# A change to a kernel

A Trainium2 kernel in raw Bass. Each change is traced through the code before it is run; then its result is given, and at the end why.

## The inputs

From the reference program:

~~~python
kernel_name = 'mk_vit_tower_d1_tok_img4096_r4_4be77d'
~~~

The reference program's inputs, by name, type and shape:

~~~text
x: float32 [64, 64, 64, 2]
L0_tok_A_abslog: float32 [64, 64]
L0_tok_A_phase: float32 [64, 64]
L0_attn_Wqkv: float32 [1024, 1088]
L0_attn_Wo: float32 [1024, 1024]
L0_ffn_A_w: float32 [512, 1024]
L0_ffn_B_w: float32 [1024, 512]
L0_ffn_Wq_w: float32 [16, 1024]
L0_ffn_keys: float32 [64, 16]
~~~

## The kernel

This version passes the check below. Parts that the changes do not touch are left out, as marked.

~~~python
import math
from contextlib import ExitStack
import numpy as np
import concourse.bass as bass
from concourse import mybir
F32 = mybir.dt.float32
F16 = mybir.dt.float16
I32 = mybir.dt.int32
# ... lines 9 to 15 stand in the diff
HEADS, DH = 32, 32
NE, RANK, TOPK, RDIM = 64, 8, 16, 16
BOT = NE * RANK
KT = HID // P
ZT = BOT // P
WO_PARTS = 4
TILES = BATCH * SEQ // P
# ... lines 23 to 25 left out
HALF = 512
NQ, NA, NB = 4, 16, 16
TK = NA + NB + NQ
HC = 4
CHUNKS = SEQ // HC
A_COLS, Q_COLS, B_COLS = slice(0, NA), slice(NA, NA + NQ), slice(NA + NQ, TK)
# ... lines 32 to 52 left out
BANK_OF = {user: bank for bank, users in BANKS.items() for user, _ in users}
# ... lines 54 to 60 left out
def wait(eng, sem, value):
    if isinstance(value, int) and value <= 0:
        return
    eng.wait_ge(sem, value)
# ... lines 65 to 72 left out
def vit_layer(nc, x, abslog, phase, wqkv, wo, aw, bw, wq, keys,
              ident_c, alibi_c, times_c, out):
    ctx = ExitStack()
    with ctx:
        def sb(name, shape, dt=F32):
            return ctx.enter_context(nc.sbuf_tensor(name, shape, dt))
        def sem(name):
            return ctx.enter_context(nc.semaphore(name))
        h_dram = nc.dram_tensor("h_rows", [BATCH * SEQ, HID], F32, kind="Internal").ap()
        QKV = HID + 2 * DH
        wqkv_s = sb("wqkv_s", [P, 2, KT, QKV], F16)
        wa_s = sb("wa_s", [P, 2, KT, BOT], F16)
        wr_s = sb("wr_s", [P, 2, KT, NE], F16)
        wb_s = sb("wb_s", [P, 2, ZT, HID], F16)
        wo_s = sb("wo_s", [P, 2, KT, HID], F16)
        stage = sb("stage", [P, KT * QKV])
        stage_a = wb_s[:, :, :, :].rearrange("p s k n -> p (s k n)").bitcast(F32)
        ident = sb("ident", [P, P])
        scales = sb("scales", [P, 5, 8])
# ... lines 92 to 94 left out
        RW, QW, AW, OW, BW = range(5)
# ... lines 96 to 98 left out
        def take(cols, dt=F32, rows=P):
            at = top[0]
            n = cols if dt == F32 else (cols + 1) // 2
            top[0] += n
            assert top[0] <= ARENA, top[0]
            v = arena[0:rows, at:at + n]
            return v if dt == F32 else v.bitcast(dt)
        al_s, ph_s = take(MODES, rows=SEQ), take(MODES, rows=SEQ)
        xin = [take(HC * 2 * MODES, rows=BATCH) for _ in range(2)]
        aT, phT = take(SEQ), take(SEQ)
        g4 = take(9 * SEQ).rearrange("p (k h) -> p k h", k=9)
        units = take(2 * SEQ).rearrange("p (m h) -> p m h", m=2)
        times = take(2 * TK).rearrange("p (v k) -> p v k", v=2)
        quarter = take(2)
        vtab = [take(SEQ * TK).rearrange("p (h k) -> p h k", k=TK) for _ in range(2)]
        gtab = [take(SEQ * NQ).rearrange("p (h q) -> p h q", q=NQ) for _ in range(2)]
        RW_ = NA * NB
        DW_ = NQ * BATCH
        at_parts = top[0]
# ... lines 118 to 123 stand in the diff
        top[0] = 0
        h_in = take(HID)
        h_res = take(HID)
        h_mid = [take(HID) for _ in range(2)]
        xn1, xn2 = h_in, take(HID)
        x_rows = take(2 * HID, F16)
        x1T = take(2 * HID, F16).rearrange("p (s k t) -> p s k t", s=2, k=KT)
        x2T = take(2 * HID, F16).rearrange("p (s k t) -> p s k t", s=2, k=KT)
        attT = take(2 * HID, F16).rearrange("p (s k t) -> p s k t", s=2, k=KT)
        qT = take(2 * HID, F16).rearrange("p (s g t) -> p s g t", s=2, g=KT)
        z_rows = take(2 * BOT, F16)
        zT = take(2 * BOT, F16).rearrange("p (s k t) -> p s k t", s=2, k=ZT)
        HP = HEADS * SEQ // 2
        p_rows = stage[:, 2 * HP * 2:2 * HP * 3].bitcast(F16).rearrange("t (p s w) -> t p s w", p=2, s=2)
        pT = stage[:, 2 * HP * 3:2 * HP * 4].bitcast(F16).rearrange("w (p s u t) -> w p s u t", p=2, s=2, t=P)
        k_rep = take(4 * DH)
        k_blk = take(2 * 2 * 4 * SEQ, F16).rearrange("p (s b j k) -> p s b j k", s=2, b=2, j=4)
        v_rows = take(2 * 2 * DH)
        v_blk = [take(2 * 2 * 2 * DH, F16).rearrange("p (s w) -> p s w", s=2) for _ in range(2)]
        probs = take(HEADS * SEQ)
        alibi = take(HEADS * SEQ)
        nmax, ssum, srec = take(HEADS), take(HEADS), take(HEADS)
        zg = take(BOT)
        bn = take(24).rearrange("p (l k) -> p l k", l=2)
        mv = take(4).rearrange("p (l k) -> p l k", l=2)
        rs = take(16).rearrange("p (l k) -> p l k", l=2)
        half_neg = take(1)
        r_sc, r_w1, r_w2, r_sel, r_exp, r_gate = (take(NE) for _ in range(6))
        m8a, m8b = take(8), take(8)
# ... lines 153 to 158 stand in the diff
        const_in = sem("const_in")
        tab_in = sem("tab_in")
        x_in = [sem(f"x_in{n}") for n in range(2)]
        k_stored = [sem(f"k_stored{n}") for n in range(2)]
        wqkv_in, wo_in, a_in, b_in = sem("wqkv_in"), sem("wo_in"), sem("a_in"), sem("b_in")
        poles_T = sem("poles_T")
        dve_steps = sem("dve_steps")
        poles_copied = sem("poles_copied")
        exponent_ready = sem("exponent_ready")
# ... lines 168 to 177 left out
        d_parts_ready = sem("d_parts_ready")
        r_ready = sem("r_ready")
        d_ready = sem("d_ready")
# ... lines 181 to 190 stand in the diff
        prep_hi = sem("prep_hi")
        prep_free = sem("prep_free")
# ... lines 193 to 227 left out
        def take_bank(eng, user, i):
            wait(eng, free[BANK_OF[user]], uses_before(user, i))
        def phase1_over(eng):
            eng.wait_ge(krow_ready, SEQ)
            for b in range(2):
                eng.wait_ge(k_stored[b], 64 * CHUNKS // 2)
        def apart(eng):
            eng.sem_inc(passed)
        block = ctx.enter_context(nc.Block())
        @block.sync
        def _(sp):
            for dst, src in ((ident[:, :], ident_c), (al_s, abslog), (ph_s, phase)):
                sp.dma_start(dst, src).then_inc(const_in, 16)
            sp.dma_start(times, times_c).then_inc(tab_in, 16)
            sp.dma_start(keys_s[0:NE, :], keys).then_inc(const_in, 16)
            sp.dma_start(wq_s, wq).then_inc(const_in, 16)
            x_v = x.rearrange("c h n t -> c (h n t)")
            def load_x(n, buf):
                w = HC * 2 * MODES
                sp.dma_start(xin[buf], x_v[:, bass.ds(n * w, w)]).then_inc(x_in[buf], 16)
            load_x(0, 0)
            load_x(1, 1)
            sp.dma_start(stage[:, :].rearrange("p (k n) -> p k n", k=KT),
                         wqkv.rearrange("(k p) n -> p k n", p=P)).then_inc(wqkv_in, 16)
            sp.dma_start(stage_a.rearrange("p (m k) -> p m k", m=ZT),
                         aw.rearrange("(m p) k -> p m k", p=P)).then_inc(a_in, 16)
# ... lines 254 to 267 stand in the diff
                store_k(n - 1, (n - 1) % 2)
            with sp.Fori(3, 3 + KT // 2) as j:
                for b in range(2):
# ... lines 271 to 274 left out
                    sp.dma_start(stage[:, bass.ds((n - 6) * HID, HID)],
                                 wo[bass.ds((n - 6) * P, P), :]).then_inc(wo_in, 16)
# ... lines 277 to 280 left out
            def load(dst, tile, done):
                sp.dma_start(dst, h_dram[bass.ds(tile * P, P), :]).then_inc(done, 16)
# ... lines 283 to 287 left out
            def step(i, odd, on):
# ... lines 289 to 330 left out
                if on("ffn"):
# ... lines 332 to 334 left out
                    apart(sp)
                    sp.dma_start(out[bass.ds((i - 2) * P, P), :], h_mid[odd]).then_inc(out_stored, 16)
# ... lines 337 to 339 left out
        def _(pe):
            eye = ident[:, :]
            pe.wait_ge(const_in, 16 * 5)
            for src, at in ((al_s, 0), (ph_s, 1)):
                for half in range(2):
                    mm = pe.matmul(ps[half * 64:half * 64 + 64, at, 0:SEQ], src, ident[0:SEQ, 0:SEQ],
                                   start=True, stop=True)
            mm.then_inc(poles_T, 1)
            pe.matmul(ps[0:RDIM, 2, 0:NE], keys_s[0:NE, :], ident[0:NE, 0:NE],
                      start=True, stop=True).then_inc(keys_T, 1)
            pe.wait_ge(keys_Ts, 1)
            for k in range(KT):
                mm = pe.matmul(ps[:, 3, k * NE:(k + 1) * NE], wq_s[:, k * P:(k + 1) * P], keysT_s[:, :],
# ... lines 353 to 358 stand in the diff
                apart(pe)
                v = xin[b].rearrange("c (h n t) -> c h t n", h=HC, t=2)
                for t in range(2):
                    for h in range(HC):
                        for half in range(2):
                            mm = pe.matmul(ps[half * 64:half * 64 + 64, b, (t * HC + h) * 64:(t * HC + h + 1) * 64],
                                           v[:, h, t, :], ident[0:BATCH, 0:BATCH], start=True, stop=True)
                mm.then_inc(xT_ready, 1)
# ... lines 367 to 381 stand in the diff
            chunk_turn(3, 1, 1)
            with pe.Fori(1, CHUNKS // 2 - 1) as j:
                for b in range(2):
                    chunk_contract(2 * j + b, b)
                    chunk_turn(2 * j + b + 2, j + 1, b)
# ... lines 387 to 392 stand in the diff
                if n in (0, KT):
                    pe.wait_ge(wscale, w + 1)
                if KT <= n < KT + 4:
                    take_bank(pe, f"s_{n % 4}", 1)
                wait(pe, prep_free, n - 3)
                for m in range(4):
                    mm = pe.transpose(bank[f"sc{n % 4}"][:, m * P:(m + 1) * P],
                                      src[:, 4 * part + m, g * P:(g + 1) * P], eye)
                mm.then_inc(prep_full, 1)
# ... lines 402 to 405 left out
            def product(dst, xt, w, ktiles, cols):
                return product_part(dst, xt, w, ktiles, cols, 0, ktiles)
            def product_part(dst, xt, w, ktiles, cols, k0, k1):
                for k in range(k0, k1):
                    for n, (s, ws) in enumerate(PASSES):
                        mm = pe.matmul(dst, xt[:, s, k, :], w[:, ws, k, cols],
                                       start=(k == 0 and n == 0), stop=(k == ktiles - 1 and n == 2))
                return mm
            def fill(user, i, mm):
                mm.then_inc(full[BANK_OF[user]], 1)
            def q_tiles(user, m0, m1):
                for m in range(m0, m1):
                    for k in range(KT):
                        for n, (s, ws) in enumerate(PASSES):
                            mm = pe.matmul(bank[BANK_OF[user]][:, (m % 4) * P:(m % 4 + 1) * P],
# ... lines 421 to 423 left out
            def scores(i, p):
# ... lines 425 to 430 left out
                for g in range(4):
                    for m, (s, ks) in enumerate(PASSES):
                        for r in range(2):
                            rows = slice(r * 64, (r + 1) * 64)
                            for b in range(2):
                                mm = pe.matmul(bank[f"sc{2 * p + r}"][b * 64:(b + 1) * 64, g * P:(g + 1) * P],
# ... lines 437 to 441 left out
            def attend(i, p, odd):
# ... lines 443 to 445 left out
                take_bank(pe, f"a_{p}", i)
                att = bank[BANK_OF[f"a_{p}"]].rearrange("p (c b t) -> p c b t", c=4, b=2)
                for b in range(2):
                    for m, (s, vs) in enumerate(PASSES):
                        for r in range(2):
                            mm = pe.matmul(att[r * 64:(r + 1) * 64, :, b, :],
# ... lines 452 to 454 left out
                fill(f"a_{p}", i, mm)
            def step(i, odd, on):
                if isinstance(i, int) and i == 0:
                    pe.wait_ge(wqkv_lo, KT)
                    pe.wait_ge(router_lo, 1)
                    pe.wait_ge(blocks_zero, 1)
                preparing = isinstance(i, int) and i == 1
                if on("attn"):
# ... lines 463 to 468 stand in the diff
                        if m == 3:
                            fill("q_0", i, mm)
                        if preparing:
                            prepare(KT + m)
                    wait(pe, keys_copied, i + 1)
                    take_bank(pe, "kT", i)
                    fill("kT", i, pe.transpose(bank["small"][:, 0:P], k_rep, eye))
                    take_bank(pe, "q_1", i)
                    q_tiles("q_1", 4, 6)
                    if preparing:
# ... lines 479 to 481 left out
                if preparing:
# ... lines 483 to 485 left out
                if on("ffn"):
                    wait(pe, x2_turned, 16 * (i - 1))
                    take_bank(pe, "r", i)
# ... lines 489 to 494 stand in the diff
                if on("proj"):
                    attend(i, 0, odd)
                    attend(i, 1, odd)
                if on("ffn"):
                    fill("z", i, product_part(bank["wide0"], x2T, wa_s, KT, slice(0, BOT), 2, KT))
                if on("proj"):
                    if isinstance(i, int) and i == 1:
                        pe.wait_ge(wo_lo, WO_PARTS)
                    emptied(pe, "a_1", i)
                    take_bank(pe, "o_0", i)
                    fill("o_0", i, product(bank["wide1"], attT, wo_s, KT, slice(0, HALF)))
                    take_bank(pe, "o_1", i)
                    fill("o_1", i, product(bank["wide2"], attT, wo_s, KT, slice(HALF, HID)))
                if on("ffn"):
                    wait(pe, z_turned, 16 * (i - 1))
                    take_bank(pe, "f_0", i)
                    fill("f_0", i, product(bank["wide0"], zT, wb_s, ZT, slice(0, HALF)))
                    take_bank(pe, "f_1", i)
                    fill("f_1", i, product(bank["sc3"], zT, wb_s, ZT, slice(HALF, HID)))
            steps(pe, step)
        @block.scalar
        def _(act):
# ... lines 517 to 522 stand in the diff
            act.wait_ge(quarter_set, 2)
            act.wait_ge(turn_ready, 1)
            for v, rows, cols, sign in ((0, im, A_COLS, -1), (0, im, Q_COLS, 1),
                                        (1, re, slice(0, NA + NQ), -1), (1, every, B_COLS, 1)):
                act.activation(vtab[v][rows, :, cols], turn[rows, :, cols], ACT.Sin,
                               scale=sign * TURN).then_inc(sin_done, 1)
            act.wait_ge(turn_ready, 2)
            for v, rows, cols, sign in ((0, re, slice(0, NA + NQ), 1), (0, every, B_COLS, 1),
                                        (1, im, A_COLS, -1), (1, im, Q_COLS, 1)):
                bias = quarter[rows, 0:1] if sign == 1 else quarter[rows, 1:2]
# ... lines 533 to 546 stand in the diff
                chunk(2 + b, 1, b)
                if b == 0:
                    act.wait_ge(wscale, QW + 1)
                for k in range(b * KT // 2, (b + 1) * KT // 2):
                    act.activation(wqkv_s[:, 0, k, :], stage[:, k * QKV:(k + 1) * QKV], cp,
                                   scale=scales[:, QW, 4:5]).then_inc(wqkv_hi, 1)
# ... lines 553 to 555 left out
            def prepare(n):
                w, g, part = PREPS[n]
                act.wait_ge(prep_full, n + 1)
                act.activation(ffn_weight(w)[1][:, 0, g, part * HALF:(part + 1) * HALF], bank[f"sc{n % 4}"], cp,
                               scale=scales[:, w, 4:5]).then_inc(prep_hi, 1)
            def split_wo(m):
                n = KT // WO_PARTS
                act.activation(wo_s[:, 0, m * n:(m + 1) * n, :],
                               stage[:, m * n * HID:(m + 1) * n * HID].rearrange("p (k n) -> p k n", n=HID), cp,
                               scale=scales[:, OW, 4:5]).then_inc(wo_hi, 1)
            act.wait_ge(wscale, AW + 1)
# ... lines 567 to 569 left out
            def hi(user, i, dst, done):
                filled(act, user, i)
                act.activation(dst, bank[BANK_OF[user]], cp).then_inc(done, 1)
            def halves(t, k0, nk):
                return t[:, 0, k0:k0 + nk, :].rearrange("p k t -> p (k t)")
            def step(i, odd, on):
                preparing = isinstance(i, int) and i == 1
                if on("ffn"):
                    wait(act, xn2_ready, i - 1)
                    wait(act, x1_turned, 16 * (min(i + 1, TILES) if isinstance(i, int) else i + 1))
                    act.activation(x_rows[:, 0:HID], xn2, cp).then_inc(x2_hi, 1)
                if on("attn"):
                    filled(act, "kv", i)
                    act.activation(k_rep.rearrange("p (j d) -> p j d", j=4),
                                   bank["small"][:, 0:DH].unsqueeze(1).broadcast_to([P, 4, DH]),
                                   cp).then_inc(keys_copied, 1)
# ... lines 586 to 595 left out
                    if isinstance(i, int) and i == 0:
                        act.wait_ge(wscale, OW + 1)
# ... lines 598 to 606 left out
                    act.activation(v_blk[odd][:, 0, :], v_rows, cp).then_inc(v_hi, 1)
# ... lines 608 to 616 left out
                if on("next"):
# ... lines 618 to 622 left out
                    act.activation(x_rows[:, 0:HID], xn1, cp).then_inc(x1_hi, 1)
# ... lines 624 to 637 left out
                if on("ffn"):
                    emptied(act, "z", i)
                    wait(act, z_turned, 16 * (i - 2))
                    act.activation(z_rows[:, 0:BOT], zg, cp).then_inc(z_hi, 1)
                if on("attn"):
                    exps(1)
                    if isinstance(i, int) and i == 0:
                        act.wait_ge(wo_lo, WO_PARTS)
                    for p in range(2):
                        wait(act, probs_ready, 2 * i + p + 1)
                        wait(act, probs_turned[p], 16 * i)
                        act.activation(p_rows[:, p, 0, :], probs[:, p * HP:(p + 1) * HP], cp).then_inc(probs_hi, 1)
            steps(act, step)
        @block.gpsimd
        def _(pool):
            def link(ins, n):
                ins.then_inc(pool_steps, 1)
# ... lines 655 to 668 stand in the diff
            pool.wait_ge(sin_done, 8)
            pool.tensor_tensor(re, vtab[0][:, :, one], etab[:, :, one], ALU.mult).then_inc(pole_read, 1)
# ... lines 671 to 677 stand in the diff
            link(pool.tensor_tensor(t4, re, phT, ALU.mult), 2)
            pool.tensor_tensor(gre, t0, t1, ALU.add)
            link(pool.tensor_tensor(gim, t3, t4, ALU.subtract), 3)
# ... lines 681 to 683 left out
            def chunk(n, b):
                wait(pool, r_parts_ready, n + 1)
                pool.tensor_tensor(r_full[b], r_full[b], r_term, ALU.add).then_inc(r_ready, 1)
                wait(pool, d_parts_ready, n + 1)
# ... lines 688 to 698 stand in the diff
            pool.memset(half_neg, -0.5).then_inc(blocks_zero, 1)
            pool.wait_ge(blocks_zero, 1)
            def rstd(l, n):
                done, v, base = rsd[l], rs[:, l, :], 6 * (n)
                wait(pool, mv_ready[l], n + 1)
                apart(pool)
# ... lines 705 to 712 left out
                apart(pool)
                pool.tensor_scalar(v[:, 4:5], v[:, 3:4], -0.5, 1.5, ALU.mult, ALU.add).then_inc(done, 1)
                pool.wait_ge(done, base + 5)
                pool.tensor_tensor(v[:, 5:6], v[:, 1:2], v[:, 4:5], ALU.mult).then_inc(done, 1)
# ... lines 717 to 728 stand in the diff
            cnt = [0]
            def link(ins):
                cnt[0] += 1
                ins.then_inc(dve_steps, 1)
                dve.wait_ge(dve_steps, cnt[0])
            def wrap(dst, src, n_):
                link(dve.tensor_scalar(n_, src, 1 / (2 * math.pi), ROUND, ALU.mult, ALU.add))
                link(dve.tensor_scalar(n_, n_, ROUND, None, ALU.subtract))
                link(dve.scalar_tensor_tensor(dst, n_, -TWO_PI_HI, src, ALU.mult, ALU.add))
                link(dve.scalar_tensor_tensor(dst, n_, -TWO_PI_LO, dst, ALU.mult, ALU.add))
            dve.wait_ge(poles_T, 1)
# ... lines 740 to 745 stand in the diff
            link(dve.tensor_scalar(p_hi, p_hi, ROUND_13, None, ALU.subtract))
            for m, power in ((0, NB), (1, NA * NB)):
                link(dve.tensor_scalar(units[:, m, :], p_hi, float(power), None, ALU.mult))
            link(dve.scalar_tensor_tensor(p_lo, p_hi, -TWO_PI_HI, phT, ALU.mult, ALU.add))
            link(dve.scalar_tensor_tensor(p_lo, p_hi, -TWO_PI_LO, p_lo, ALU.mult, ALU.add))
            link(dve.tensor_scalar(p_lo, p_lo, 1 / (2 * math.pi), None, ALU.mult))
            link(dve.tensor_tensor(p_sum, p_hi, p_lo, ALU.add))
            whole = g4[:, 4:6, :]
            link(dve.tensor_scalar(whole, units, ROUND, ROUND, ALU.add, ALU.subtract))
# ... lines 755 to 761 stand in the diff
                                        times[:, 1, cols].unsqueeze(1).broadcast_to([P, SEQ, w]), ALU.mult)
                link(ins)
            link(dve.tensor_scalar(turn_abs, turn, ROUND, ROUND, ALU.add, ALU.subtract))
            dve.tensor_tensor(turn, turn, turn_abs, ALU.subtract).then_inc(turn_ready, 1)
            dve.wait_ge(turn_ready, 1)
            dve.tensor_scalar(turn_abs.bitcast(I32), turn.bitcast(I32), 0x7FFFFFFF, None,
# ... lines 768 to 775 stand in the diff
                link(dve.reciprocal(scales[:, w, 3:4], scales[:, w, 2:3]))
# ... lines 777 to 796 stand in the diff
            tmp = [turn[:, :, v * NQ:(v + 1) * NQ] for v in range(2)]
            dve.tensor_tensor(gtab[0], s1, grb, ALU.mult)
            dve.tensor_tensor(tmp[0], s2, gib, ALU.mult)
            dve.tensor_tensor(gtab[1], s2, grb, ALU.mult)
            link(dve.tensor_tensor(tmp[1], s1, gib, ALU.mult))
# ... lines 802 to 817 stand in the diff
                                             xs.unsqueeze(2).broadcast_to([P, HC, NQ, BATCH]),
                                             gtab[v][:, hs, :].unsqueeze(3).broadcast_to([P, HC, NQ, BATCH]), ALU.mult)
                wait(dve, r_ready, n)
                r_product(r_term, 1)
                wait(dve, k_ready, HC * (n - 1))
                r_product(r_full[b], 0).then_inc(r_parts_ready, 1)
                wait(dve, xT_ready, n + 1)
                d_product(d_full[b], 0)
                wait(dve, d_ready, n)
# ... lines 827 to 837 stand in the diff
                    chunk(2 * j + b, b)
                    wait(dve, wqkv_hi, 2 * j + b - 3)
                    k = bass.ds(2 * j + b - 4, 1)
                    dve.scalar_tensor_tensor(
                        wqkv_s[:, 1, k, :], stage[:, :].rearrange("p (k n) -> p k n", k=KT)[:, k, :],
                        scales[:, QW, 4:5], wqkv_s[:, 0, k, :], ALU.mult, ALU.subtract).then_inc(wqkv_lo, 1)
# ... lines 844 to 846 left out
            dve.wait_ge(a_in, 16)
            weight_max(AW, stage_a)
# ... lines 849 to 855 stand in the diff
                w, g, part = PREPS[n]
                cols, dst = slice(part * HALF, (part + 1) * HALF), ffn_weight(w)[1]
                dve.wait_ge(prep_hi, n + 1)
                dve.scalar_tensor_tensor(dst[:, 1, g, cols], bank[f"sc{n % 4}"], scales[:, w, 4:5],
                                         dst[:, 0, g, cols], ALU.mult, ALU.subtract).then_inc(prep_free, 1)
            for n in range(KT):
                prepare(n)
            link(dve.scalar_tensor_tensor(c_score, inv[QW], SOFT_SCALE, inv[QW], ALU.mult, ALU.mult))
            phase1_over(dve)
            def lo(user, i, t, k0, nk, done, count):
                wait(dve, done, count)
                dve.tensor_tensor(t[:, 1, k0:k0 + nk, :].rearrange("p k t -> p (k t)"), bank[BANK_OF[user]],
                                  t[:, 0, k0:k0 + nk, :].rearrange("p k t -> p (k t)"),
                                  ALU.subtract).then_inc(free[BANK_OF[user]], 1)
            def norm_stats(l, src, n):
                for k in range(2):
                    dve.bn_stats(bn[:, l, 6 * k:6 * k + 6], src[:, k * HALF:(k + 1) * HALF]).then_inc(stats1, 1)
# ... lines 873 to 875 left out
            def normalise(l, src, dst, n, done):
                wait(dve, rsd[l], 6 * (n + 1))
                dve.tensor_scalar(dst, src, mv[:, l, 0:1], rs[:, l, 5:6], ALU.subtract, ALU.mult).then_inc(done, 1)
            def split_wo(m):
# ... lines 880 to 882 left out
                dve.scalar_tensor_tensor(wo_s[:, 1, m * n:(m + 1) * n, :].rearrange("p k n -> p (k n)"),
                                         stage[:, cols], scales[:, OW, 4:5],
                                         wo_s[:, 0, m * n:(m + 1) * n, :].rearrange("p k n -> p (k n)"),
                                         ALU.mult, ALU.subtract).then_inc(wo_lo, 1)
            def step(i, odd, on):
                if on("ffn"):
                    wait(dve, x2_hi, i - 1)
                    dve.tensor_tensor(x_rows[:, HID:2 * HID], xn2, x_rows[:, 0:HID], ALU.subtract).then_inc(x2_lo, 1)
# ... lines 891 to 893 left out
                if on("attn"):
                    lo("q_0", i, qT, 0, 4, q_hi, 2 * i + 1)
                    wait(dve, keys_hi, i + 1)
                    for j in range(4):
                        rows = slice(j * 32, j * 32 + 32)
                        ins = dve.tensor_tensor(k_blk[rows, 1, :, j, :],
# ... lines 900 to 903 left out
                    dve.tensor_tensor(v_blk[odd][:, 1, :], v_rows, v_blk[odd][:, 0, :], ALU.subtract).then_inc(v_lo, 1)
# ... lines 905 to 917 left out
                if on("ffn"):
# ... lines 919 to 921 left out
                    dve.tensor_scalar(r_sc, bank["small"][:, 0:NE], inv[RW], None, ALU.mult).then_inc(free["small"], 1)
# ... lines 923 to 936 left out
                    dve.tensor_scalar(r_exp, r_sc, m8a[:, 0:1], None, ALU.subtract).then_inc(route, 1)
# ... lines 938 to 948 left out
                def row_max(n):
                    emptied(dve, f"s_{2 * n + 1}", i)
                    hh = slice(n * 16, (n + 1) * 16)
                    dve.tensor_reduce(nmax[:, hh], p3[:, hh, :], AX, ALU.max, negate=True).then_inc(max_ready, 1)
# ... lines 953 to 973 left out
                if on("next"):
                    wait(dve, x1_hi, i + 2)
                    dve.tensor_tensor(x_rows[:, HID:2 * HID], xn1, x_rows[:, 0:HID], ALU.subtract).then_inc(x1_lo, 1)
                if on("ffn"):
                    wait(dve, z_hi, i - 1)
                    dve.tensor_tensor(z_rows[:, BOT:2 * BOT], zg, z_rows[:, 0:BOT], ALU.subtract).then_inc(z_lo, 1)
# ... lines 980 to 987 left out
                def low_probs(n):
                    wait(dve, probs_hi, 2 * i + n + 1)
                    dve.tensor_tensor(p_rows[:, n, 1, :], probs[:, n * HP:(n + 1) * HP], p_rows[:, n, 0, :],
                                      ALU.subtract).then_inc(probs_lo, 1)
# ... lines 992 to 1014 left out
                if on("proj"):
                    middle(1)
                    wait(dve, stats2, 2 * i)
                    apart(dve)
# ... lines 1019 to 1023 left out
                if on("ffn"):
                    result(0)
                    result(1)
# ... lines 1027 to 1040 stand in the diff
    base = 2.0 ** (-2.0 ** (-(math.log2(n) - 3)))
    return (base ** np.arange(1, n + 1, dtype=np.float64)).astype(np.float32)
def _constants():
    ident = np.eye(P, dtype=np.float32)
    pos = np.arange(SEQ)
    bias = _slopes(HEADS)[None, :, None] * (pos[None, None, :] - pos[:, None, None]).astype(np.float32)
    bias = np.where(pos[None, None, :] <= pos[:, None, None], bias, np.float32(-1e30)).astype(np.float32)
    alibi = np.concatenate([bias, bias]).reshape(P, HEADS * SEQ)
    powers = np.zeros((2, TK), np.float32)
    for cols, unit in ((A_COLS, NB), (Q_COLS, NA * NB), (B_COLS, 1)):
        powers[1, cols] = np.arange(cols.stop - cols.start)
        powers[0, cols] = unit * powers[1, cols]
    times = np.ascontiguousarray(np.broadcast_to(powers.reshape(-1), (P, 2 * TK)))
    return {"ident": ident, "alibi": alibi, "times": times}
# ... lines 1055 to 1069 left out
~~~

## The check

Each version is built for the chip and then run in the instruction-level simulator with its race detector on. The run must end, and the outputs must be finite and agree with the reference within bounds. A version can fail by a data race, a semaphore race, a deadlock, NaN or inf, wrong values, a read of memory that it has not written, or a refusal by the build. The simulator fills memory that was never written with NaN and refuses most reads of bytes that still belong to an earlier tile.

## Change 1, to the kernel above

~~~diff
--- before.py
+++ after.py
@@ -9,7 +9,6 @@
 ALU = mybir.AluOpType
 ACT = mybir.ActivationFunctionType
 AX = mybir.AxisListType.X
-RMAX = bass.bass_isa.ReduceOp.max
 P = 128
 BATCH, SEQ, HID = 64, 64, 1024
 MODES = 64
@@ -118,6 +117,7 @@
         r_full, d_full = ([take(HC * RW_) for _ in range(2)] for _ in range(2))
         r_term, d_term = take(HC * RW_), take(HC * DW_)
         krow = [take(HC * HALF) for _ in range(2)]
+        router = take(KT * NE)
         wq_s = krow[1][0:RDIM, 0:HID]
         top[0] = at_parts
         turn, turn_abs, etab = (take(SEQ * TK).rearrange("p (h k) -> p h k", k=TK) for _ in range(3))
@@ -153,6 +153,8 @@
         r_one = take(4)
         ps = ctx.enter_context(nc.psum_tensor("ps", [P, 8, HALF], F32))
         bank = {name: ps[:, n, :] for n, name in enumerate(BANKS)}
+        k_bank = [ps[:, 2 + e, :] for e in range(2)]
+        alpha = [ps[:, 4 + 2 * v:6 + 2 * v, :].rearrange("p b (h k) -> p (b h) k", k=NA) for v in range(2)]
         full = {b: sem(f"{b}_full") for b in BANKS}
         free = {b: sem(f"{b}_free") for b in BANKS}
         passed = sem("passed")
@@ -181,10 +183,11 @@
         k_ready = sem("k_ready")
         krow_ready = sem("krow_ready")
         wmax = sem("wmax")
-        wmax_all = sem("wmax_all")
+        wmax_spread = sem("wmax_spread")
         wscale = sem("wscale")
         wqkv_hi, wqkv_lo = sem("wqkv_hi"), sem("wqkv_lo")
         wo_hi, wo_lo = sem("wo_hi"), sem("wo_lo")
+        router_out = sem("router_out")
         router_filled, router_hi, router_lo = sem("router_filled"), sem("router_hi"), sem("router_lo")
         pool_steps = sem("pool_steps")
         prep_full = sem("prep_full")
@@ -254,14 +257,14 @@
             def next_x(n, b):
                 wait(sp, xT_ready, n + 1)
                 load_x(n + 2, b)
-            k_v = h_dram.rearrange("(c h) (qh ql r) -> ql c h qh r", h=SEQ, ql=2, r=RW_)
+            k_v = h_dram.rearrange("(c h) t -> h c t", h=SEQ)
             def store_k(n, b):
-                wait(sp, krow_ready, HC * (n + 1))
-                src = krow[b].rearrange("p (h q r) -> p h q r", h=HC, q=2)
-                for ql in range(2):
-                    for qh in range(2):
-                        sp.dma_start(k_v[ql, :, bass.ds(n * HC, HC), qh, :],
-                                     src[ql * BATCH:(ql + 1) * BATCH, :, qh, :]).then_inc(k_stored[b], 16)
+                for s in range(2):
+                    wait(sp, krow_ready, HC * n + 2 * s + 2)
+                    for j in range(2):
+                        apart(sp)
+                        sp.dma_start(k_v[bass.ds(n * HC + 2 * s + j, 1)].rearrange("h c t -> (h c) t"),
+                                     krow[b][j * BATCH:(j + 1) * BATCH, s * HID:(s + 1) * HID]).then_inc(k_stored[b], 16)
             next_x(0, 0)
             for n in range(1, 6):
                 next_x(n, n % 2)
@@ -353,6 +356,9 @@
                                start=True, stop=True)
             mm.then_inc(router_filled, 1)
             pe.wait_ge(poles_copied, 2)
+            def spread_max(w, to):
+                pe.wait_ge(wmax, w + 1)
+                pe.matmul(to, scales[:, w, 0:1].broadcast_to([P, P]), eye, start=True, stop=True).then_inc(wmax_spread, 1)
             def chunk_turn(n, j, b):
                 pe.wait_ge(x_in[b], 16 * (j + 1))
                 wait(pe, d_parts_ready, n - 1)
@@ -367,15 +373,22 @@
             def chunk_contract(n, b):
                 wait(pe, r_ready, n + 1)
                 wait(pe, d_ready, n + 1)
-                for h in range(HC):
-                    wait(pe, krow_ready, HC * (n - 1) + h + 1)
-                    for q in range(2):
-                        mm = pe.matmul(ps[:, 4 + h, q * RW_:(q + 1) * RW_],
-                                       d_full[b][:, h * DW_ + q * P:h * DW_ + (q + 1) * P],
-                                       r_full[b][:, h * RW_:(h + 1) * RW_], start=True, stop=True)
-                    mm.then_inc(k_ready, 1)
+                for s in range(2):
+                    for e in range(2):
+                        wait(pe, krow_ready, HC * n + 2 * s + e - 1)
+                        for q in (2 * e, 2 * e + 1):
+                            for j in range(2):
+                                h = 2 * s + j
+                                mm = pe.matmul(k_bank[e][j * 64:(j + 1) * 64, (q % 2) * RW_:(q % 2 + 1) * RW_],
+                                               d_full[b][:, h * DW_ + q * BATCH:h * DW_ + (q + 1) * BATCH],
+                                               r_full[b][:, h * RW_:(h + 1) * RW_], start=True, stop=True)
+                        mm.then_inc(k_ready, 1)
             for b in range(2):
                 chunk_turn(b, 0, b)
+            spread_max(RW, ps[:, 2, 0:P])
+            spread_max(QW, ps[:, 2, P:2 * P])
+            pe.wait_ge(wscale, QW + 1)
+            pe.wait_ge(router_out, 1)
             chunk_contract(0, 0)
             chunk_turn(2, 1, 0)
             chunk_contract(1, 1)
@@ -387,6 +400,7 @@
             for b in range(2):
                 chunk_contract(CHUNKS - 2 + b, b)
             pe.wait_ge(krow_ready, SEQ)
+            spread_max(AW, bank["sc3"][:, 0:P])
             def prepare(n):
                 w, g, part = PREPS[n]
                 src, _ = ffn_weight(w)
@@ -463,6 +477,11 @@
                     wait(pe, x1_turned, 16 * (i + 1))
                     take_bank(pe, "kv", i)
                     fill("kv", i, product(bank["small"][:, 0:2 * DH], x1T, wqkv_s, KT, slice(HID, QKV)))
+                    if isinstance(i, int) and i == 0:
+                        spread_max(OW, bank["sc3"][:, 0:P])
+                    if preparing:
+                        take_bank(pe, "s_3", i)
+                        spread_max(BW, bank["sc3"][:, 0:P])
                     take_bank(pe, "q_0", i)
                     for m in range(4):
                         mm = q_tiles("q_0", m, m + 1)
@@ -489,6 +508,8 @@
                     fill("r", i, product(bank["small"][:, 0:NE], x2T, wr_s, KT, slice(0, NE)))
                     take_bank(pe, "z", i)
                     product_part(bank["wide0"], x2T, wa_s, KT, slice(0, BOT), 0, 2)
+                if isinstance(i, int) and i == 0:
+                    pe.wait_ge(wscale, OW + 1)
                 if on("attn"):
                     scores(i, 0)
                     scores(i, 1)
@@ -517,6 +538,8 @@
             cp = ACT.Copy
             act.wait_ge(keys_T, 1)
             act.activation(keysT_s[:, :], ps[0:RDIM, 2, 0:NE], cp).then_inc(keys_Ts, 1)
+            act.wait_ge(router_filled, 1)
+            act.activation(router, ps[:, 3, :], cp).then_inc(router_out, 1)
             act.wait_ge(exponent_ready, 1)
             act.activation(etab, etab, ACT.Exp).then_inc(exp_done, 1)
             re, im, every = slice(0, MODES), slice(MODES, P), slice(0, P)
@@ -533,14 +556,14 @@
                 act.activation(vtab[v][rows, :, cols], turn_abs[rows, :, cols], ACT.Sin, bias=bias,
                                scale=-sign * TURN).then_inc(sin_done, 1)
             act.wait_ge(wscale, RW + 1)
-            act.activation(wr_s[:, 0, :, :].rearrange("p k e -> p (k e)"), ps[:, 3, :], cp,
+            act.activation(wr_s[:, 0, :, :].rearrange("p k e -> p (k e)"), router, cp,
                            scale=scales[:, RW, 4:5]).then_inc(router_hi, 1)
             def chunk(n, j, b):
                 if not isinstance(j, int) or j > 0:
                     act.wait_ge(k_stored[b], 64 * j)
-                for h in range(HC):
-                    wait(act, k_ready, HC * n + h + 1)
-                    act.activation(krow[b][:, h * HALF:(h + 1) * HALF], ps[:, 4 + h, :], cp).then_inc(krow_ready, 1)
+                for u in range(HC):
+                    wait(act, k_ready, HC * n + u + 1)
+                    act.activation(krow[b][:, u * HALF:(u + 1) * HALF], k_bank[u % 2], cp).then_inc(krow_ready, 1)
             for b in range(2):
                 chunk(b, 0, b)
             for b in range(2):
@@ -655,14 +678,6 @@
                 pool.wait_ge(pool_steps, n)
             pool.memset(quarter[:, 0:1], math.pi / 2).then_inc(quarter_set, 1)
             pool.memset(quarter[:, 1:2], -math.pi / 2).then_inc(quarter_set, 1)
-            pool.wait_ge(poles_copied, 2)
-            pool.wait_ge(tab_in, 16)
-            pool.tensor_tensor(etab, aT.unsqueeze(2).broadcast_to([P, SEQ, TK]),
-                               times[:, 0, :].unsqueeze(1).broadcast_to([P, SEQ, TK]),
-                               ALU.mult).then_inc(exponent_ready, 1)
-            def scale_of_all(w):
-                pool.wait_ge(wmax, w + 1)
-                pool.partition_all_reduce(scales[:, w, 1:2], scales[:, w, 0:1], P, RMAX).then_inc(wmax_all, 1)
             re, im, t2, t0, t1, t3, t4, gre, gim = (g4[:, k, :] for k in range(9))
             one = NA + NQ + 1
             pool.wait_ge(exp_done, 1)
@@ -671,7 +686,6 @@
             pool.tensor_tensor(im, vtab[1][:, :, one], etab[:, :, one], ALU.mult).then_inc(pole_read, 1)
             pool.wait_ge(pole_read, 2)
             link(pool.tensor_scalar(re, re, -1.0, None, ALU.add), 1)
-            scale_of_all(RW)
             pool.tensor_tensor(t0, re, aT, ALU.mult)
             pool.tensor_tensor(t1, im, phT, ALU.mult)
             pool.tensor_tensor(t3, im, aT, ALU.mult)
@@ -688,11 +702,9 @@
                 pool.tensor_tensor(d_full[b], d_full[b], d_term, ALU.add).then_inc(d_ready, 1)
             for b in range(2):
                 chunk(b, b)
-            scale_of_all(QW)
             with pool.Fori(1, CHUNKS // 2) as j:
                 for b in range(2):
                     chunk(2 * j + b, b)
-            scale_of_all(AW)
             phase1_over(pool)
             link(pool.memset(k_blk, 0.0), 4)
             link(pool.memset(v_rows, 0.0), 5)
@@ -717,12 +729,8 @@
             def step(i, odd, on):
                 if on("next"):
                     rstd(0, i + 1)
-                if isinstance(i, int) and i == -1:
-                    scale_of_all(OW)
                 if on("proj"):
                     rstd(1, i - 1)
-                if isinstance(i, int) and i == 0:
-                    scale_of_all(BW)
             steps(pool, step)
         @block.vector
         def _(dve):
@@ -740,6 +748,10 @@
             dve.tensor_copy(aT, ps[:, 0, 0:SEQ]).then_inc(poles_copied, 1)
             dve.tensor_copy(phT, ps[:, 1, 0:SEQ]).then_inc(poles_copied, 1)
             dve.wait_ge(poles_copied, 2)
+            dve.wait_ge(tab_in, 16)
+            dve.tensor_tensor(etab, aT.unsqueeze(2).broadcast_to([P, SEQ, TK]),
+                              times[:, 0, :].unsqueeze(1).broadcast_to([P, SEQ, TK]),
+                              ALU.mult).then_inc(exponent_ready, 1)
             wrap(phT, phT, g4[:, 3, :])
             p_hi, p_lo, p_sum, p_tmp = (g4[:, k, :] for k in range(4))
             link(dve.tensor_scalar(p_hi, phT, 1 / (2 * math.pi), ROUND_13, ALU.mult, ALU.add))
@@ -755,7 +767,6 @@
             link(dve.tensor_tensor(units, units, whole, ALU.subtract))
             for m, power in ((0, NB), (1, NA * NB)):
                 link(dve.scalar_tensor_tensor(units[:, m, :], p_lo, float(power), units[:, m, :], ALU.mult, ALU.add))
-            dve.wait_ge(tab_in, 16)
             for unit, cols in ((units[:, 0, :], A_COLS), (units[:, 1, :], Q_COLS), (p_sum, B_COLS)):
                 w = cols.stop - cols.start
                 ins = dve.tensor_tensor(turn[:, :, cols], unit.unsqueeze(2).broadcast_to([P, SEQ, w]),
@@ -768,8 +779,9 @@
                               ALU.bitwise_and).then_inc(turn_ready, 1)
             def weight_max(w, view):
                 dve.tensor_reduce(scales[:, w, 0:1], view, AX, ALU.max, apply_absolute_value=True).then_inc(wmax, 1)
-            def weight_scale(w):
-                dve.wait_ge(wmax_all, w + 1)
+            def weight_scale(w, spread):
+                dve.wait_ge(wmax_spread, w + 1)
+                link(dve.tensor_reduce(scales[:, w, 1:2], spread, AX, ALU.max))
                 link(dve.tensor_scalar(scales[:, w, 1:2], scales[:, w, 1:2], 1e-30, None, ALU.max))
                 link(dve.tensor_scalar(scales[:, w, 2:3].bitcast(I32), scales[:, w, 1:2].bitcast(I32),
                                        0x7F800000, None, ALU.bitwise_and))
@@ -777,20 +789,22 @@
                 link(dve.tensor_scalar(scales[:, w, 5:6], scales[:, w, 2:3], 0.125, None, ALU.mult))
                 dve.tensor_scalar(scales[:, w, 4:5], scales[:, w, 3:4], 8.0, None, ALU.mult).then_inc(wscale, 1)
                 dve.wait_ge(wscale, w + 1)
-            dve.wait_ge(wqkv_in, 16)
-            wqkv_cut = KT // 2 * QKV
-            dve.tensor_reduce(scales[:, QW, 1:2], stage[:, 0:wqkv_cut], AX, ALU.max, apply_absolute_value=True)
-            dve.wait_ge(router_filled, 1)
-            weight_max(RW, ps[:, 3, :])
+            dve.wait_ge(router_out, 1)
+            weight_max(RW, router)
             den, t0 = g4[:, 2, :], units[:, 0, :]
             link(dve.scalar_tensor_tensor(den, aT, 0.5, aT, ALU.mult, ALU.mult))
             link(dve.scalar_tensor_tensor(t0, phT, 0.5, phT, ALU.mult, ALU.mult))
             link(dve.tensor_tensor(t0, den, t0, ALU.add))
             dve.reciprocal(den, t0).then_inc(poles_inverse, 1)
+            dve.wait_ge(wqkv_in, 16)
+            weight_max(QW, stage[:, :])
             dve.wait_ge(pole_read, 2)
-            link(dve.tensor_tensor(vtab[0], vtab[0], etab, ALU.mult))
-            weight_scale(RW)
-            link(dve.tensor_tensor(vtab[1], vtab[1], etab, ALU.mult))
+            rest = slice(NA, TK)
+            for v in range(2):
+                dve.tensor_tensor(alpha[v], vtab[v][:, :, A_COLS], etab[:, :, A_COLS], ALU.mult)
+                link(dve.tensor_tensor(vtab[v][:, :, rest], vtab[v][:, :, rest], etab[:, :, rest], ALU.mult))
+            weight_scale(RW, ps[:, 2, 0:P])
+            weight_scale(QW, ps[:, 2, P:2 * P])
             dve.wait_ge(g_ready, 2)
             s1, s2 = (vtab[v][:, :, Q_COLS] for v in range(2))
             grb, gib = (g4[:, k, :].unsqueeze(2).broadcast_to([P, SEQ, NQ]) for k in (7, 8))
@@ -802,16 +816,12 @@
             dve.tensor_tensor(gtab[0], gtab[0], tmp[0], ALU.add).then_inc(tabs_ready, 1)
             dve.tensor_tensor(gtab[1], gtab[1], tmp[1], ALU.subtract).then_inc(tabs_ready, 1)
             dve.wait_ge(tabs_ready, 2)
-            dve.wait_ge(router_hi, 1)
-            dve.scalar_tensor_tensor(wr_s[:, 1, :, :].rearrange("p k e -> p (k e)"), ps[:, 3, :], scales[:, RW, 4:5],
-                                     wr_s[:, 0, :, :].rearrange("p k e -> p (k e)"),
-                                     ALU.mult, ALU.subtract).then_inc(router_lo, 1)
             def chunk(n, b):
                 hs = bass.ds(n * HC, HC)
                 def r_product(dst, v):
-                    alpha = vtab[v][:, hs, A_COLS].unsqueeze(3).broadcast_to([P, HC, NA, NB])
-                    beta = vtab[v][:, hs, B_COLS].unsqueeze(2).broadcast_to([P, HC, NA, NB])
-                    return dve.tensor_tensor(dst.rearrange("p (h a b) -> p h a b", h=HC, a=NA), alpha, beta, ALU.mult)
+                    a = alpha[v][:, hs, :].unsqueeze(3).broadcast_to([P, HC, NA, NB])
+                    b = vtab[v][:, hs, B_COLS].unsqueeze(2).broadcast_to([P, HC, NA, NB])
+                    return dve.tensor_tensor(dst.rearrange("p (h a b) -> p h a b", h=HC, a=NA), a, b, ALU.mult)
                 def d_product(dst, v):
                     xs = ps[:, b, v * HC * 64:(v + 1) * HC * 64].rearrange("p (h c) -> p h c", h=HC)
                     return dve.tensor_tensor(dst.rearrange("p (h q c) -> p h q c", h=HC, q=NQ),
@@ -827,11 +837,11 @@
                 d_product(d_term, 1).then_inc(d_parts_ready, 1)
             for b in range(2):
                 chunk(b, b)
-            link(dve.tensor_reduce(scales[:, QW, 2:3], stage[:, wqkv_cut:KT * QKV], AX, ALU.max,
-                                   apply_absolute_value=True))
-            dve.tensor_tensor(scales[:, QW, 0:1], scales[:, QW, 1:2], scales[:, QW, 2:3], ALU.max).then_inc(wmax, 1)
+            dve.wait_ge(router_hi, 1)
+            dve.scalar_tensor_tensor(wr_s[:, 1, :, :].rearrange("p k e -> p (k e)"), router, scales[:, RW, 4:5],
+                                     wr_s[:, 0, :, :].rearrange("p k e -> p (k e)"),
+                                     ALU.mult, ALU.subtract).then_inc(router_lo, 1)
             chunk(2, 0)
-            weight_scale(QW)
             chunk(3, 1)
             with dve.Fori(2, 2 + KT // 2) as j:
                 for b in range(2):
@@ -849,7 +859,7 @@
             dve.wait_ge(wo_in, 16 * KT)
             wo_cut = KT // 4 * HID
             dve.tensor_reduce(scales[:, OW, 1:2], stage[:, 0:wo_cut], AX, ALU.max, apply_absolute_value=True)
-            weight_scale(AW)
+            weight_scale(AW, bank["sc3"][:, 0:P])
             inv = [scales[:, w, 5:6] for w in range(5)]
             c_score, c_proj, c_ffn = (consts[:, k:k + 1] for k in range(3))
             def prepare(n):
@@ -1027,14 +1037,14 @@
                 if isinstance(i, int) and i == 0:
                     dve.wait_ge(b_in, 16)
                     weight_max(BW, stage[:, 0:ZT * HID])
-                    weight_scale(BW)
+                    weight_scale(BW, bank["sc3"][:, 0:P])
                     link(dve.scalar_tensor_tensor(c_ffn, inv[AW], FFN_SCALE, inv[BW], ALU.mult, ALU.mult))
                 if isinstance(i, int) and i == -1:
                     link(dve.tensor_reduce(scales[:, OW, 2:3], stage[:, wo_cut:KT * HID], AX, ALU.max,
                                            apply_absolute_value=True))
                     dve.tensor_tensor(scales[:, OW, 0:1], scales[:, OW, 1:2], scales[:, OW, 2:3],
                                       ALU.max).then_inc(wmax, 1)
-                    weight_scale(OW)
+                    weight_scale(OW, bank["sc3"][:, 0:P])
                     link(dve.tensor_tensor(c_proj, inv[QW], inv[OW], ALU.mult))
             steps(dve, step)
 def _slopes(n):
~~~

### Trace

1. The hunks, in order.
- `RMAX` goes.
- `router = take(KT * NE)` adds 512 arena words.
- `k_bank` names PSUM banks 2 and 3; `alpha` names banks 4-5 and 6-7.
- `wmax_all` becomes `wmax_spread`; `router_out` is new.
- SP stores whole rows, two heads per pair of units.
- PE gains `spread_max` (bank 2, later sc3). `chunk_contract` now makes four units over two banks.
- ACT copies the router product out of bank 3 and reads `k_bank[u % 2]`.
- Pool loses the `etab` product and all five all-reduces.
- DVE makes `etab`, writes `alpha` to PSUM, takes both early maxima before chunk 0, and reduces the spread rows.
- `router_lo` moves after chunks 0 and 1.

2. Space. The words before `at_parts` are 128 + 1024 + 128 + 576 + 128 + 72 + 2 + 4608 + 512 = 7178. After it stand r_full 2048, d_full 2048, r_term 1024, d_term 1024, krow 4096 and router 512, which is 10752. The sum is 17930 words. The second layout comes to about 17440. `ARENA` is on a left-out line, so the assert cannot be checked. In bytes, the layout's words are 71720 and the printed weights and stage are 137216. With about 1 KiB of small tensors this is near 210,000 of about 212,800 usable, so SBUF itself can hold it.

3. Aliases of `router`. It lies at 10240..10752 past `at_parts`, while `turn`, `turn_abs` and `etab` end at 6912 and `wq_s` lies in krow[1] (8192..10240). The phase-2 tiles above it are written after `phase1_over`, which needs `krow_ready` 64. Its last readers are ACT's `router_hi` and DVE's `router_lo`, both before chunk 2's products on DVE. `krow_ready` 64 needs those products, so reuse is ordered.

4. Router path. PE fills bank 3 and increments `router_filled`. ACT waits for 1, copies all 512 columns and increments `router_out`. DVE waits on that before `weight_max(RW, router)`. PE waits `router_out` before contraction 0 writes bank 3. The later reads use the SBUF copy.

5. Spread arithmetic. The matmul gives out[m, n] = sum over k of scales[k] * eye[k, n] = scales[n], so each output row holds all 128 maxima. The free-axis max of it is the all-partition max. Operands are SBUF, the output is fp32 in PSUM, 128 columns. DVE's RW and QW maxima are written before `wmax` 1 and 2. Counts over the kernel are RW 1, QW 2, AW 3, OW 4, BW 5, the same order in DVE's program, PE's program and `wscale`.

6. Bank 2. The keys' transpose there is read by ACT before `keys_Ts`, on which PE has waited. Contraction 0 follows `pe.wait_ge(wscale, QW + 1)`, so both spread reads are over. Question: can the QW matmul meet DVE's read of the RW columns? DVE waits only `wmax_spread` 1 for that read, and the QW matmul is gated by `wmax` 2 alone. No semaphore orders them. Bytes differ (0:128 against 128:256), the bank and quadrants are the same, and the Trainium skill's PSUM page says that simultaneous access to one bank × quadrant collides whatever the bytes. By time, PE is let go at `wmax` 2, while DVE still has `pole_read`, two alpha products of 1024 elements and two of 1280 before the read. An overlap needs PE delayed by several microseconds, for example by `x_in` for the first turns. This stays an open hazard but an unlikely overlap.

7. Contraction units. With U = 4n + 2s + e, PE waits `krow_ready` for U - 1, which covers unit U - 2, the last user of bank 2 + e. For n = 0 the values are -1, 0, 1, 2. For n = 7, s = 1, e = 0 the value is 29 with U = 30. For n = 15 the last is 62 with U = 63. ACT waits `k_ready` U + 1. Each unit has four matmuls writing disjoint 64-row by 256-column parts with `start=True`. The second start in a quadrant clears bits only, and nothing accumulates.

8. Data mapping. Unit (s, e) row j*64 + c, column (q % 2)*256 + r goes to krow column s*1024 + q*256 + r. SP stores rows j*64..j*64+63 and that 1024-wide span to head 4n + 2s + j, where t = q*256 + r. The former layout `(qh ql r)` gives the same t. SP waits 4n + 2s + 2, both units of the pair. Four stores of 16 give 64 per chunk, matching `64 * j` and `64 * CHUNKS // 2`. The grouping `(h c)` has h of size 1, so its stride carries no information; nothing printed shows the builder refusing it.

9. `alpha`. 64 heads × 16 is 1024 words, exactly two contiguous banks. DVE writes fp32 there, and phase 1 now has no other user of banks 4-7. Each product has one PSUM and one SBUF input, within the one-PSUM-input rule. The local `b` in `r_product` does not alter chunk's `b`. Pool's reads of column 21 precede `pole_read` 2, and DVE rewrites columns 16..35 only after it. The linked product after each alpha write completes later in DVE's FIFO.

10. `etab` on DVE. It follows `poles_copied` 2 and `tab_in`, before `wrap` changes phT. Pool's removed waits for these are covered by `exp_done`, since ACT needs `exponent_ready`. Pool's reads of the wrapped phT follow `sin_done`, hence `turn_ready`.

11. Deadlock at the start. PE turns 0 and 1, then needs `wmax` 2. DVE needs `router_out`, which ACT gives before waiting for the exponent, and `wqkv_in`. Then `pole_read` comes from Pool after exp and sine. `wscale` 2 frees PE. ACT's `router_hi` needs only `wscale` 1, so DVE's wait for it after chunk 1 ends. No cycle is found.

12. AW. PE waits `krow_ready` 64 and `wmax` 3, so alpha, k banks and x banks are all idle whichever bank sc3 is. `prepare(0)` waits `wscale` 3 before any transposes.

13. OW. DVE, at the end of step -1, waits `wmax_spread` 4. PE issues it in step 0 after `x1_turned` 16, whose x1_lo came earlier in DVE's step -1. sc3's last reader is DVE's `prepare(7)`, before `wmax` 4 in the same FIFO. PE waits `wscale` 4 before the scores write sc3.

14. BW. DVE, at the end of step 0, waits for 5. PE's step 1 needs x1 of tile 1 and the free s_3, both produced earlier in step 0. `prepare(KT)` waits `wscale` 5. The q banks cannot be the sc banks, as prepares run between q tiles while q_0 is unread.

15. Weighing. Counts, layout and waits agree across SP, PE, ACT and DVE. Open are the unseen `ARENA`, the size-1 grouping, and the unordered RW read beside the QW spread in bank 2. That last one is the riskiest: the bytes are disjoint and DVE's long products separate them in time, though no semaphore does. `pe.wait_ge(wscale, QW + 1)` closes the byte-level reuse of the bank. The forecast is a pass, with a bank conflict the likeliest failure.

Verdict before the run: it passes the check (chance of passing: 62 in 100).

### Result

The version failed with a data race.

~~~text
PsumBankConflict: PSUM bank conflict (core 0): DVE READ(ps) and the earlier PE WRITE(ps) both use PSUM bank 2, partitions 0-31, and nothing orders them: the earlier instruction is PE instruction #47 and engine DVE is only synchronized with PE instructions through #46.
Prior Instruction I-744 :  PE Matmult wait:S[wmax]>=2 out=[dt.float32@ps_set+1152:[[4096, 128], [1, 128]]] in=[dt.float32@ident_set:[[128, 128], [1, 128]], dt.float32@scales_set+8:[[40, 128], [0, 128]]] start_tensor_calc=True stop_tensor_calc=True tile_size=(128, 128) tile_position=(0, 0)  update:S[wmax_spread]++1
Current Instruction I-6254 : DVE TensorReduce wait:S[wmax_spread]>=1 out=[dt.float32@scales_set+1:[[40, 128], [1, 1]]] in=[dt.float32@ps_set+1024:[[4096, 128], [1, 128]]] op=AluOpType.max axis=AxisListType.X  update:S[dve_steps]++1
~~~

## Trying a fix

Step 6 found it: `I-744`, PE #47, is the QW spread gated by `wmax` 2, and `I-6254` is DVE's RW reduction, whose `wmax_spread` 1 covers only PE #46. DVE must wait for both spreads before reading bank 2.

~~~diff
--- before.py
+++ after.py
@@ -804,4 +804,5 @@
                 dve.tensor_tensor(alpha[v], vtab[v][:, :, A_COLS], etab[:, :, A_COLS], ALU.mult)
                 link(dve.tensor_tensor(vtab[v][:, :, rest], vtab[v][:, :, rest], etab[:, :, rest], ALU.mult))
+            dve.wait_ge(wmax_spread, QW + 1)
             weight_scale(RW, ps[:, 2, 0:P])
             weight_scale(QW, ps[:, 2, P:2 * P])
~~~

With `QW + 1` equal to 2, both matmuls complete before DVE's first read, and PE leaves bank 2 alone until `wscale` 2. No cycle arises: DVE raised `wmax` to 2 earlier, and PE needs nothing later from it. The AW, OW and BW spreads are each followed by a `wscale` wait. Remaining risks are faults hidden behind this one, such as the new store view or left-out bank assignments. Chance of passing: 83 in 100.

The patched version passed the check.

The pass confirms the added order: RW's read now follows both spreads. It was not run on a chip. "DVE must wait for both" is too strong: PE could wait for `wscale` 1 before the QW spread. "PE needs nothing later from it" holds only up to that spread; `pe.wait_ge(wscale, QW + 1)` comes next. That the `wscale` waits in `prepare` are those of AW and BW rests on `PREPS`, which stands in left-out lines.

## Why change 1 failed

PSUM conflicts count by bank and partitions, so disjoint columns do not separate the two accesses; the PSUM page of the Trainium skill gives the same rule per bank × 32-partition quadrant. Before the change, Pool's all-reduce kept these maxima in SBUF, so no spread used PSUM.

On a chip an actual overlap would raise `PSUM_COLLISION` and can corrupt the read, as that page states. DVE's intervening products make it unlikely; no semaphore excludes it.

The trace in hindsight. Step 6 found the exact pair, "No semaphore orders them", and then set it aside as "an unlikely overlap", judged by durations. The check fails a pair that nothing orders, whatever the simulated times are, so the missing order was already the verdict. Step 15 repeated the mistake: it named this pair the riskiest point, then forecast a pass because the bytes are disjoint and DVE's products take long. Its remark on `pe.wait_ge(wscale, QW + 1)` is true but does not help here: that wait stands after both spreads and guards the contraction's reuse of bank 2, not this pair.

Step 5 checked the order of the `wmax_spread` counts, which is right, and step 6 correctly added what the wait for 1 leaves free to run; only the weight given to it was wrong. The second layout in step 2 was asserted without its terms being shown; it played no part in the result.

To carry over. When one 32-partition quadrant of a PSUM bank receives two results that another engine reads one at a time, check that the wait for the first read also orders the second write, or that the second write waits for the read. Disjoint columns and long work in between are no ordering.
